# A change to a kernel

A Trainium2 kernel in raw Bass for eight cores. Each change is traced through the code before it is run; then its result is given, and at the end why.

## The inputs

From the reference program:

~~~python
kernel_name = 'mk_adaln_d1_jaxref_1024_45a2c3'
~~~

The reference program's inputs, by name, type and shape, before any split over the cores:

~~~text
L0_attn_X: float32 [8, 2048, 1024]
L0_attn_Wq: float32 [1024, 1024]
L0_attn_Wk: float32 [1024, 1024]
L0_attn_Wv: float32 [1024, 1024]
L0_attn_W_G: float32 [1024, 1024]
L0_attn_W_O: float32 [1024, 1024]
L0_ffn_W1: float32 [1024, 4096]
L0_ffn_b1: float32 [4096]
L0_ffn_quantum_phases: float32 [4096]
L0_ffn_quantum_weights_real: float32 [4096]
L0_ffn_quantum_weights_imag: float32 [4096]
L0_ffn_W2: float32 [4096, 1024]
L0_ffn_b2: float32 [1024]
L0_c: float32 [8, 1024]
L0_wmod: float32 [1024, 6144]
~~~

## The kernel

This version passes the check below. Parts that the changes do not touch are left out, as marked.

~~~python
import numpy as np
import ml_dtypes
from contextlib import ExitStack
import concourse.bass as bass
import concourse.mybir as mybir
from concourse.bass_utils import run_bass_kernel_spmd
F32 = mybir.dt.float32
BF16 = mybir.dt.bfloat16
AF = mybir.ActivationFunctionType
ALU = mybir.AluOpType
AX = mybir.AxisListType
S, D, H, DH = 2048, 1024, 8, 128
DFF = 4096
# ... lines 14 to 16 left out
PI_HI = float(np.float32(3.140625))
PI_LO = float(np.float32(np.pi - 3.140625))
GAMMAS = 1.0 - np.exp2(-5.0 - np.arange(8, dtype=np.float64))
GAMMA_C = [float(g ** 128) for g in GAMMAS]
# ... lines 21 to 27 stand in the diff
    cst["cols"] = np.concatenate(
        [np.stack([GAMMAS[h] ** (-n) for h in range(8)], axis=1),
         np.full((128, 1), 1e-5),
         np.stack([1e-6 * 128.0 * GAMMAS[h] ** (-2.0 * n) for h in range(8)], axis=1)],
        axis=1).astype(np.float32)
    return cst
STREAM = []
for _dk in range(8):
    STREAM += [("ca", _dk), ("sa", _dk)]
N_EARLY = len(STREAM)
STREAM += [("x", 4 + i) for i in range(12)]
N_X = len(STREAM)
# ... lines 40 to 52 stand in the diff
            behind[i] = last[s]
        count[s] += 1
        last[s] = i
    return slot, nth, behind
def row_slot_table():
    place = {}
    for k in range(8):
        place[("ga", k)] = k
# ... lines 61 to 70 stand in the diff
        count[slot] += 1
    return table
# ... lines 73 to 79 left out
def bank_table():
    order = [("hT", 0, dk) for dk in range(8)] + [("vg", 0, j) for j in range(16)]
    first = len(order)
    for t in range(NT):
# ... lines 84 to 87 left out
        for s in range(8):
# ... lines 89 to 93 left out
            if t > 0:
                order.append(("wo", t - 1, s))
            if t == 0:
                order += [("hT", 1, dk) for dk in HT_STEP[s]]
    for fk in range(32):
        if fk in TAIL_GT:
            order.append(("gT", 24 + TAIL_GT[fk]))
        order.append(("w1", 0, fk))
        if 10 <= fk < 18:
            order.append(("wo", 3, fk - 10))
    wide = order.index(("wo", 3, 7)) + 1
    for t in range(NT):
        if t > 0:
            order += [("w1", t, fk) for fk in range(32)]
        if t == 0:
            order += [("w2", 0, m) for m in range(8)]
# ... lines 110 to 113 left out
    for i, key in enumerate(order):
# ... lines 115 to 118 left out
def build_program():
    nc = bass.Bass("TRN2", target_bir_lowering=False)
    X_h = nc.dram_tensor("L0_attn_X", [S, D], F32, kind="ExternalInput").ap()
    Wq_h = nc.dram_tensor("Wq_by_head", [D, D], F32, kind="ExternalInput").ap()
    Wk_h = nc.dram_tensor("Wk_by_head", [D, D], F32, kind="ExternalInput").ap()
    Wv_h = nc.dram_tensor("L0_attn_Wv", [D, D], F32, kind="ExternalInput").ap()
    Wg_h = nc.dram_tensor("L0_attn_W_G", [D, D], F32, kind="ExternalInput").ap()
    Wo_h = nc.dram_tensor("L0_attn_W_O", [D, D], F32, kind="ExternalInput").ap()
    W1_h = nc.dram_tensor("L0_ffn_W1", [D, DFF], F32, kind="ExternalInput").ap()
    W2_h = nc.dram_tensor("L0_ffn_W2", [DFF, D], F32, kind="ExternalInput").ap()
    vec_h = nc.dram_tensor("vecs", [128, 128], F32, kind="ExternalInput").ap()
    b2_h = nc.dram_tensor("L0_ffn_b2", [1, D], F32, kind="ExternalInput").ap()
    c_h = nc.dram_tensor("c_row", [1, D], F32, kind="ExternalInput").ap()
    wmT_h = nc.dram_tensor("wmod_T", [6 * D, D], F32, kind="ExternalInput").ap()
    cst_h = {}
    for name, arr in host_constants().items():
        dt = BF16 if arr.dtype == ml_dtypes.bfloat16 else F32
        cst_h[name] = nc.dram_tensor(name, list(arr.shape), dt, kind="ExternalInput").ap()
    x2_h = nc.dram_tensor("x2_scratch", [S, D], F32).ap()
    out_h = nc.dram_tensor("OUT", [S, D], F32, kind="ExternalOutput").ap()
    BASE = 16512
    def at(name, off, shape, dtype=F32):
        return nc.alloc_sbuf_tensor_at(name, shape, dtype, offset=BASE + off)
# ... lines 142 to 146 left out
    wo = at("wo", 65536, [128, 8, 1024], BF16)
# ... lines 148 to 152 left out
    w2 = [at("w2q0", 81920, [128, 8, 1024], BF16), at("w2q1", 114688, [128, 8, 1024], BF16),
          at("w2q2", 98304, [128, 8, 1024], BF16), at("w2q3", 65536, [128, 8, 1024], BF16)]
# ... lines 155 to 160 stand in the diff
    mp = at("mp", A + 15360, [128, 8, 128], BF16)
    qring = [at(f"qring{i}", A + 17408 + 1024 * i, [128, 4, 128], BF16) for i in range(3)]
    kring = [at(f"kring{i}", A + 20480 + 1024 * i, [128, 4, 128], BF16) for i in range(2)]
    abuf = [at(f"abuf{i}", A + 23552 + 1024 * i, [128, 4, 128], BF16) for i in range(2)]
    ktm = [at(f"ktm{i}", A + 25600 + 1024 * i, [128, 4, 128], BF16) for i in range(2)]
    gated = [at(f"gated{i}", A + 27648 + 1024 * i, [128, 4, 128], BF16) for i in range(3)]
    mb = at("mb", A + 30720, [128, 3, 128], BF16)
    junk = at("junk", A + 31744, [128, 4, 128], BF16)
# ... lines 169 to 172 left out
    slots += [at(f"slot{4 + i}", A + 8192 + 4096 * i, [128, 1024]) for i in range(4)]
    rows = [at("row0", 194560, [128, 1024]), at("row1", 202752, [128, 1024]),
            at("row2", 106496, [128, 1024]), at("row3", 110592, [128, 1024])]
    rows += [at(f"row{4 + i}", 65536 + 4096 * i, [128, 1024]) for i in range(4)]
    rows += [at(f"row{8 + i}", 172032 + 4096 * i, [128, 1024]) for i in range(2)]
# ... lines 178 to 184 stand in the diff
    gbb2 = at("gbb2", 198656, [128, 1024])
    ga = at("ga", 198656, [128, 1024])
    u_b = [at(f"u{i}", 202752 + 1024 * i, [128, 512], BF16) for i in range(2)]
    t_b = [at(f"t{i}", 204800 + 2048 * i, [128, 512]) for i in range(2)]
    C = 208896
    id_bf = at("id_bf_sb", C, [128, 128], BF16)
    ones = at("ones_sb", C + 256, [128, 128])
# ... lines 192 to 196 left out
    cb_c = at("cb_c", C + 1472, [128, 8])
# ... lines 198 to 212 left out
    vmean = at("vmean", A + 31744, [128, 8, 8])
    gb_c = at("gb_c", C + 2496, [128, 8])
# ... lines 215 to 218 left out
    def hT_of(tt):
        return hbuf[tt % 2] if tt < 4 else hT0
# ... lines 221 to 223 left out
    with ExitStack() as ctx:
        def sem(name):
            return ctx.enter_context(nc.semaphore(name))
        psum = [ctx.enter_context(nc.psum_tensor(f"pb{i}", [128, 512], F32)) for i in range(8)]
        s_vecs = sem("s_vecs_loaded")
# ... lines 229 to 236 stand in the diff
        s_x0s = sem("s_x0_std_ready")
        s_x0n = sem("s_x0_normalised")
        s_h0 = sem("s_h0_modulated")
        s_ld = [sem(f"s_slot{i}_loaded") for i in range(8)]
        s_cons = sem("s_stream_item_used")
# ... lines 242 to 244 left out
        s_wvl = sem("s_wv_left_half_centred_dve")
        s_wva = sem("s_wv_left_half_centred_act")
        s_wvp = sem("s_wv_right_half_centred")
        s_lr = [sem(f"s_row{i}_loaded") for i in range(12)]
        s_col = sem("s_column_summed")
# ... lines 250 to 255 stand in the diff
        s_full = [sem(f"s_bank{i}_full") for i in range(8)]
        s_free = [sem(f"s_bank{i}_copied") for i in range(8)]
        s_qarg = sem("s_quantum_args")
        s_qsin = sem("s_quantum_sines")
        s_silu = sem("s_silu_done")
# ... lines 261 to 263 left out
        s_bcol = sem("s_second_mod_columns")
# ... lines 265 to 267 left out
        s_w2 = [sem(f"s_w2q{q}_loaded") for q in range(4)]
# ... lines 269 to 288 left out
        s_tr = [sem(f"s_hpre{c}_transposed") for c in range(4)]
# ... lines 290 to 302 left out
        with nc.Block("blk") as blk:
            @blk.sync
            def _(sync):
                def issue(key):
                    kind, k = key
                    i = ITEM[key]
                    dst = slots[slot_of[i]]
                    if kind in MODSEG:
                        src = wmT_h[MODSEG[kind] * 1024 + k * 128:MODSEG[kind] * 1024 + (k + 1) * 128, :]
                    elif kind == "x":
                        src = X_h[k * 128:(k + 1) * 128, :]
                    else:
                        for e in (2 * k, 2 * k + 1):
                            sync.wait_ge(s_st[e % 3], 16 * (e // 3 + 1))
                        src = x2_h[k * 128:(k + 1) * 128, :]
                    if i in behind:
                        sync.wait_ge(s_cons, behind[i] + 1)
                    sync.dma_start(dst[:, :], src).then_inc(s_ld[slot_of[i]], 16)
                def res_load(n):
                    e = n % 32
                    rows, cs = slice((e // 2) * 128, (e // 2 + 1) * 128), slice((e % 2) * 512, (e % 2 + 1) * 512)
                    if n >= 32:
                        sync.wait_ge(s_st[e % 3], 16 * (e // 3 + 1))
                        src = x2_h[rows, cs]
                    else:
                        src = X_h[rows, cs]
                    sync.dma_start(xres[n % 3][:, :], src).then_inc(s_xl[n % 3], 16)
                def res_store(n):
                    e = n % 32
                    rows, cs = slice((e // 2) * 128, (e // 2 + 1) * 128), slice((e % 2) * 512, (e % 2 + 1) * 512)
                    if n < 32:
                        wait_copied(sync, ("wo", e // 8, e % 8))
# ... lines 335 to 342 left out
                def transposed(tt):
                    for c in range(4):
                        last = ("x", 4 * tt + c) if tt < 4 else ("x2", 4 * (tt - 4) + c)
                        sync.wait_ge(s_cons, ITEM[last] + 1)
                        sync.dma_start_transpose(hT_of(tt)[:, :, c * 128:(c + 1) * 128], hpre[:, c, :]
# ... lines 348 to 356 stand in the diff
                for k in range(8):
                    if k == 4:
                        sync.wait_ge(s_x0n, 4)
                    sync.dma_start(wvf[k][:, :], Wv_h[k * 128:(k + 1) * 128, :]).then_inc(s_wvf[k], 16)
                for c in range(4):
                    issue(("x", 4 + c))
# ... lines 363 to 365 left out
                for c in range(4):
                    issue(("x", 8 + c))
# ... lines 368 to 371 left out
                for c in range(4):
                    issue(("x", 12 + c))
# ... lines 374 to 377 left out
                for i in range(4):
                    issue(("x2", i))
                for g in range(8):
# ... lines 381 to 390 stand in the diff
                        if t < 3 and m == 0:
                            wait_full(sync, ("w1", t, 31))
# ... lines 393 to 397 left out
            def _(gpsimd):
                def head_weights(h):
                    for dst, src in ((wq, Wq_h), (wk, Wk_h)):
                        gpsimd.dma_start(dst[:, h, :, :], src[h * 128:(h + 1) * 128, :]
                                         ).then_inc(s_wqk[h], 16)
                def centre_right(k):
                    gpsimd.wait_ge(s_vm, k + 1)
                    gpsimd.tensor_tensor(wv[:, k, 512:1024].rearrange("p (h d) -> p h d", h=4),
                                         wvf[k][:, 512:1024].rearrange("p (h d) -> p h d", h=4),
                                         vmean[:, k, 4:8].unsqueeze(2).to_broadcast([128, 4, 128]),
                                         ALU.add).then_inc(s_wvp, 1)
                def row_load(nm, k):
# ... lines 410 to 419 stand in the diff
                def wo_scale_pool(k):
                    slot, nth = row_of[("wo", k)]
                    gpsimd.wait_ge(s_lr[slot], 16 * (nth + 1))
                    gpsimd.tensor_tensor(wo[:, k, :], rows[slot][:, :], ga[:, :], ALU.mult).then_inc(s_wop, 1)
                def w1_block(q, dk):
# ... lines 425 to 435 stand in the diff
                gpsimd.wait_ge(s_keep, 16)
                gpsimd.wait_ge(s_cols, 16)
                for h in range(8):
                    op = gpsimd.tensor_scalar(maskg[:, h, :], keep[:, :], cols[:, h:h + 1], None, ALU.mult)
# ... lines 440 to 451 stand in the diff
                wait_full(gpsimd, ("hT", 1, 7))
                for k in (4, 5):
                    row_load("wo", k)
                wait_full(gpsimd, ("k", 7))
                for k in (6, 7):
                    row_load("wo", k)
                for k in range(4):
                    summed("ga", k)
                    row_load("wo", k)
                gpsimd.wait_ge(s_rowc, 2)
                for k in WO_POOL:
                    wo_scale_pool(k)
                gpsimd.wait_ge(s_wod, WO_DVE.index(0) + 1)
# ... lines 465 to 500 stand in the diff
                w2_quarter(2)
                w2_quarter(3)
            @blk.tensor
            def _(tensor):
                pos = [0]
                def take(key):
# ... lines 507 to 511 left out
                    return psum[b]
                def transposes_h(tt, dk):
                    p = take(("hT", tt, dk))
                    if dk == 0:
                        tensor.wait_ge(s_cons, ITEM[("x", 4 * tt + 3)] + 1)
# ... lines 517 to 519 left out
                    mm.then_inc(sem_full(("hT", tt, dk)), 1)
# ... lines 521 to 530 left out
                def first_vg(w):
                    js = range(8) if w == "g" else range(8, 16)
                    p = {}
                    for dk in range(8):
                        if w == "g":
# ... lines 536 to 545 stand in the diff
                            _, half, c = vg_kind(0, j)
                            if dk == 0:
                                p[j] = take(("vg", 0, j))
                            mm = tensor.matmul(p[j][:, :], hT0[:, dk, c * 128:(c + 1) * 128],
                                               wt[:, dk, half * 512:(half + 1) * 512],
                                               start=(dk == 0), stop=(dk == 7))
# ... lines 552 to 558 stand in the diff
                    for half in range(2):
                        tensor.matmul(psum[3 + half][:, :], ones[:, :], diag[i][:, 4 * half:4 * half + 4, :],
                                      start=True, stop=True).then_inc(s_rowf, 1)
                def vg(t, j):
                    w, half, c = vg_kind(t, j)
                    p = take(("vg", t, j))
                    wt = wv if w == "v" else wg
                    for dk in range(8):
# ... lines 567 to 571 left out
                        mm = tensor.matmul(p[:, :], hT_of(t)[:, dk, c * 128:(c + 1) * 128],
                                           wt[:, dk, half * 512:(half + 1) * 512],
# ... lines 574 to 584 left out
                def skt(n):
# ... lines 586 to 588 left out
                    if n == 0:
                        wait_copied(tensor, ("vg", 0, 11))
# ... lines 591 to 598 stand in the diff
                        mm = tensor.matmul(psum[3][:, c * 128:(c + 1) * 128], k[:, c, :], q[:, c, :],
                                           start=True, stop=True)
# ... lines 601 to 603 left out
                    for c in range(4):
                        mm = tensor.matmul(psum[4][:, c * 128:(c + 1) * 128], k[:, c, :], id_bf[:, :],
                                           start=True, stop=True)
                    mm.then_inc(s_ktp, 1)
                def kv(n):
# ... lines 609 to 618 left out
                    for c in range(4 if n < 24 else 3):
                        mm = tensor.matmul(psum[5][:, c * 128:(c + 1) * 128], ktm[n % 2][:, c, :],
                                           v_sb[:, c, h * 128:(h + 1) * 128], start=True, stop=True)
                    mm.then_inc(s_kv, 1)
                def av(n):
                    t, h = n // 8, n % 8
                    p = psum[6 + n % 2]
# ... lines 626 to 647 left out
                def out_proj(t, g):
                    c, half = g // 2, g % 2
                    p = take(("wo", t, g))
# ... lines 651 to 656 left out
                    for h in range(8):
                        mm = tensor.matmul(p[:, :], gT[t % 2][:, h, c * 128:(c + 1) * 128],
                                           wo[:, h, half * 512:(half + 1) * 512],
                                           start=(h == 0), stop=(h == 7))
                    mm.then_inc(sem_full(("wo", t, g)), 1)
                def tail(t, j):
# ... lines 663 to 666 left out
                    elif j == 1:
                        gated_T(n0 + 4)
                        kv(n0 + 7)
                    elif j == 3:
                        av(n0 + 7)
                        gated_T(n0 + 5)
                    elif j == 5:
                        gated_T(n0 + 6)
                    elif j == 9:
                        gated_T(n0 + 7)
                def w2_part(p, m, fks, first, last):
                    c, half = m // 2, m % 2
                    for fk in fks:
                        mm = tensor.matmul(p[:, :], act[:, fk, c * 128:(c + 1) * 128],
# ... lines 681 to 687 stand in the diff
                for t in range(NT):
# ... lines 689 to 698 stand in the diff
                        proj("q", wq, n)
# ... lines 700 to 712 left out
                for t in range(NT):
                    for fk in range(32):
                        if t == 0:
# ... lines 716 to 721 stand in the diff
                            if fk == 0:
# ... lines 723 to 725 left out
                        mm.then_inc(sem_full(("w1", t, fk)), 1)
                        if t == 0 and 10 <= fk < 18:
                            out_proj(3, fk - 10)
                            if fk == 17:
                                tensor.wait_ge(s_mask, 32)
# ... lines 731 to 736 stand in the diff
                            tensor.wait_ge(s_w2[q], 128)
# ... lines 738 to 740 left out
                        for m in range(8):
                            for q in (2, 3):
                                if m == 0:
                                    tensor.wait_ge(s_w2[q], 128)
                                    tensor.wait_ge(s_act, 8 * q + 8)
                                mm = w2_part(down[m], m, range(8 * q, 8 * q + 8), False, q == 3)
                            mm.then_inc(sem_full(("w2", 0, m)), 1)
                    else:
                        for m in range(8):
                            p = take(("w2", t, m))
# ... lines 751 to 754 left out
                            mm.then_inc(sem_full(("w2", t, m)), 1)
                assert pos[0] == len(order)
            @blk.scalar
            def _(scalar):
                def hT_copy(tt, dk):
                    key = ("hT", tt, dk)
                    wait_full(scalar, key)
                    scalar.activation(hT_of(tt)[:, dk, :], bank(key)[:, :], AF.Identity,
                                      bias=sa_c[:, dk:dk + 1], scale=ca_c[:, dk:dk + 1]
                                      ).then_inc(sem_copied(key), 1)
                def modulate(tt, dk):
                    sc, bi = (ca_c, sa_c) if tt < 4 else (cb_c, sb_c)
                    if dk == 0:
                        for c in range(4):
                            scalar.wait_ge(s_tr[c], 16 * (tt - 1))
                        if tt == 4:
                            scalar.wait_ge(s_bcol, 1)
                    scalar.activation(hT_of(tt)[:, dk, :], hT_of(tt)[:, dk, :], AF.Identity,
                                      bias=bi[:, dk:dk + 1], scale=sc[:, dk:dk + 1]).then_inc(s_h2, 1)
                def first_modulate(dk):
                    scalar.wait_ge(s_ca1, dk + 1)
                    scalar.wait_ge(s_cons, ITEM[("sa", dk)] + 1)
# ... lines 777 to 779 left out
                def centre_left(k):
# ... lines 781 to 784 left out
                    op.then_inc(s_wva, 1)
                def gate_copy(i, dst):
                    for half in range(2):
                        scalar.wait_ge(s_rowf, 2 * i + half + 1)
                        scalar.activation(dst[:, half * 512:(half + 1) * 512], psum[3 + half][:, :], AF.Copy
                                          ).then_inc(s_rowc, 1)
                def vg_copy(t, j):
                    w, half, c = vg_kind(t, j)
# ... lines 793 to 795 left out
                    scalar.activation(dst[:, c, half * 512:(half + 1) * 512], bank(key)[:, :],
                                      AF.Copy if w == "v" else AF.Silu).then_inc(sem_copied(key), 1)
# ... lines 798 to 839 left out
                def tail_before(t, j):
# ... lines 841 to 848 left out
                    elif j == 1:
                        gT_copy(n0 + 4)
                    elif j == 3:
# ... lines 852 to 855 left out
                    elif j == 5:
                        gT_copy(n0 + 6)
                    elif j == 9:
                        gT_copy(n0 + 7)
# ... lines 860 to 871 stand in the diff
                    scalar.activation(stdA[:, c:c + 1], mvA[:, c, 1:2], AF.Sqrt, bias=cols[:, 8:9]
                                      ).then_inc(s_x0s, 1)
                for dk in range(8):
# ... lines 875 to 890 stand in the diff
                        if t > 0:
# ... lines 892 to 899 stand in the diff
                        if t == 1 and j == 14:
# ... lines 901 to 924 left out
                for t in range(NT):
                    for fk in range(32):
# ... lines 927 to 932 stand in the diff
                        scalar.activation(u_b[n % 2][:, :], bank(key)[:, :], AF.Sin,
                                          bias=be_c[:, fk:fk + 1], scale=0.1).then_inc(s_sin, 1)
                        if t == 0:
                            tail_behind(3, fk)
# ... lines 937 to 942 left out
            def _(vector):
# ... lines 944 to 948 left out
                def loaded(key):
                    i = ITEM[key]
# ... lines 951 to 957 stand in the diff
                    after(vector.scalar_tensor_tensor(x[:, 64:96], b1, 0.1, th, ALU.mult, ALU.add))
                    after(vector.tensor_scalar(k, x, float(1.0 / np.pi), MAGIC, ALU.mult, ALU.add))
                    after(vector.tensor_scalar(k, k, MAGIC, None, ALU.subtract))
# ... lines 961 to 966 stand in the diff
                    after(vector.scalar_tensor_tensor(p, p, -2.0, p, ALU.mult, ALU.mult))
                    after(vector.tensor_scalar(sg, p, 1.0, None, ALU.add))
                    vector.tensor_copy(be_c[:, :], r[:, 64:96])
                def quantum_amplitude():
                    sc, sg = quant[:, 4, :], quant[:, 5, :]
                    wr, wi = vecs[:, 64:96], vecs[:, 96:128]
                    vector.wait_ge(s_qsin, 1)
                    after(vector.tensor_mul(sc[:, 0:64], sc[:, 0:64], sg[:, 0:64]))
# ... lines 975 to 978 left out
                    after(vector.tensor_mul(ap_c[:, :], sc[:, 0:32], sg[:, 64:96]))
# ... lines 980 to 989 left out
                def ln_normalise(b, srcs, used):
# ... lines 991 to 994 left out
                    for c in range(4):
                        if b == 3:
                            vector.wait_ge(s_tr[c], 16)
# ... lines 998 to 1002 left out
                def ln2_normalise(t, c):
                    i = 4 * t + c
                    vector.wait_ge(s_tr[c], 16 * (t + 2))
                    x = loaded(("x2", i))
                    vector.tensor_scalar(hpre[:, c, :], x[:, :], mv2[:, i, 0:1], rstd2[:, i:i + 1],
                                         ALU.subtract, ALU.mult).then_inc(s_cons, 1)
# ... lines 1009 to 1019 left out
                def first_columns(dk):
                    for name, dst in (("ca", ca_c), ("sa", sa_c)):
                        x = loaded((name, dk))
                        vector.scalar_tensor_tensor(x[:, :], x[:, :], 1.0, silu_r[:, :], ALU.mult, ALU.mult,
                                                    accum_out=dst[:, dk:dk + 1]).then_inc(s_cons, 1)
                    vector.wait_ge(s_cons, ITEM[("ca", dk)] + 1)
                    vector.tensor_scalar(ca_c[:, dk:dk + 1], ca_c[:, dk:dk + 1], 1.0, None, ALU.add
                                         ).then_inc(s_ca1, 1)
                def row_loaded(nm, k):
                    slot, nth = row_of[(nm, k)]
                    vector.wait_ge(s_lr[slot], 16 * (nth + 1))
                    return rows[slot]
                def mod_column(nm, k, dst):
                    x = row_loaded(nm, k)
                    vector.scalar_tensor_tensor(x[:, :], x[:, :], 1.0, silu_r[:, :], ALU.mult, ALU.mult,
                                                accum_out=dst[:, k:k + 1]).then_inc(s_col, 1)
                def clamp_column(nm, col, dg):
                    vector.wait_ge(s_col, COLUMN[(nm, 7)] + 1)
                    after(vector.tensor_scalar(sgn_c[:, :], col[:, :], 0.0, 0.5, ALU.is_ge, ALU.subtract))
                    after(vector.scalar_tensor_tensor(col[:, :], col[:, :], 2.0, sgn_c[:, :], ALU.mult, ALU.mult))
                    after(vector.tensor_scalar(col[:, :], col[:, :], 0.25, 2.0, ALU.max, ALU.mult))
                    after(vector.tensor_mul(col[:, :], sgn_c[:, :], col[:, :]))
                    vector.tensor_mul(dg[:, :, :], id_bf[:, :].unsqueeze(1).to_broadcast([128, 8, 128]),
                                      col[:, :].unsqueeze(2).to_broadcast([128, 8, 128])).then_inc(s_diag, 1)
                def wo_scale(k):
                    x = row_loaded("wo", k)
                    vector.tensor_mul(wo[:, k, :], x[:, :], ga[:, :]).then_inc(s_wod, 1)
# ... lines 1047 to 1052 left out
                def centre_left(k):
                    vector.wait_ge(s_vm, k + 1)
                    vector.tensor_add(wv[:, k, 0:512].rearrange("p (h d) -> p h d", h=4),
                                      wvf[k][:, 0:512].rearrange("p (h d) -> p h d", h=4),
                                      vmean[:, k, 0:4].unsqueeze(2).to_broadcast([128, 4, 128])
                                      ).then_inc(s_wvl, 1)
                def first_v_copy(j):
                    key = ("vg", 0, j)
                    _, half, c = vg_kind(0, j)
# ... lines 1062 to 1077 left out
                def states(n):
# ... lines 1079 to 1085 left out
                    for c in range(4 if t < 3 else 3):
# ... lines 1087 to 1090 left out
                        else:
                            src = mst[:, h, :] if c == 0 else ch[:, c - 1, :]
# ... lines 1093 to 1101 left out
                def gate(n):
# ... lines 1103 to 1107 left out
                    for c in range(4):
                        op = vector.scalar_tensor_tensor(gated[n % 3][:, c, :],
                                                         psum[6 + n % 2][:, c * 128:(c + 1) * 128],
# ... lines 1111 to 1114 left out
                def residual(t, g):
                    key, n = ("wo", t, g), 8 * t + g
# ... lines 1117 to 1125 left out
                def tail(t, j):
# ... lines 1127 to 1132 left out
                    elif j == 1:
                        states(n0 + 7)
                    elif j == 3:
# ... lines 1136 to 1138 left out
                def in_slots(t):
                    return lambda c: slots[slot_of[ITEM[("x", 4 * t + c)]]]
                first_stats(0)
                for c in range(1, 4):
# ... lines 1143 to 1159 stand in the diff
                vector.wait_ge(s_maskg, 1)
                for t in range(NT):
                    for j in range(16 if t > 0 else 0):
                        tail(t - 1, j)
                        if t == 1:
                            if 1 <= j <= 5:
                                mod_column("ga", j - 1, ga_c)
                            if j == 6:
                                for k in range(5, 8):
                                    mod_column("ga", k, ga_c)
                                clamp_column("ga", ga_c, diag[0])
                                ln_stats(from_stream(2))
                                vector.wait_ge(s_rowc, 2)
                                for k in WO_DVE:
                                    wo_scale(k)
                                ln_normalise(2, in_slots(2), s_cons)
                        if t == 2:
                            if j == 6:
                                ln_stats(from_stream(3))
# ... lines 1179 to 1195 stand in the diff
                        if s >= 1:
                            mask(n - 1)
# ... lines 1198 to 1204 left out
                        if t == 0 and s == 3:
                            ln_normalise(1, in_slots(1), s_cons)
# ... lines 1207 to 1217 stand in the diff
                    for fk in range(32):
                        key, n = ("w1", t, fk), 32 * t + fk
                        if t == 0:
                            tail(3, fk)
# ... lines 1222 to 1225 left out
                        vector.scalar_tensor_tensor(tb[:, :], u_b[n % 2][:, :], ap_c[:, fk:fk + 1],
                                                    bank(key)[:, :], ALU.mult, ALU.add
                                                    ).then_inc(sem_copied(key), 1)
                        wait_copied(vector, key)
                        vector.tensor_scalar(act[:, fk, :], tb[:, :], b1_c[:, fk:fk + 1], 0.0,
# ... lines 1231 to 1243 stand in the diff
                        vector.wait_ge(s_xl[n % 3], 16 * (n // 3 + 1))
                        vector.tensor_add(xr[:, :], xr[:, :], tb[:, :]).then_inc(s_outr, 1)
    return nc
_CACHED = {}
def kernel(**inputs):
# ... lines 1249 to 1252 left out
    cst = host_constants()
    def f32(k):
        return np.ascontiguousarray(np.asarray(inputs[k]))
    def columns(a, n):
        return np.asarray(a).reshape(n, 128).T
# ... lines 1258 to 1261 left out
    for k in ["Wq", "Wk"]:
        w = f32("L0_attn_" + k).reshape(8, 128, 8, 128).transpose(2, 1, 0, 3)
        base[k + "_by_head"] = np.ascontiguousarray(w).reshape(D, D)
    wm = f32("L0_wmod").reshape(D, 6, D)
    base["wmod_T"] = np.ascontiguousarray(wm.transpose(1, 2, 0)).reshape(6 * D, D)
    base["L0_ffn_b2"] = np.ascontiguousarray(f32("L0_ffn_b2").reshape(1, D))
    vec = [columns(inputs["L0_ffn_" + k], 32) for k in
           ["b1", "quantum_phases", "quantum_weights_real", "quantum_weights_imag"]]
    for k, v in cst.items():
        base[k] = np.ascontiguousarray(v)
    in_maps = []
    for b in range(8):
        m = dict(base)
        m["L0_attn_X"] = np.ascontiguousarray(X[b])
        m["c_row"] = np.ascontiguousarray(Cc[b].reshape(1, D))
        m["vecs"] = np.ascontiguousarray(np.concatenate(vec, axis=1).astype(np.float32))
        in_maps.append(m)
    res = run_bass_kernel_spmd(nc, in_maps, core_ids=list(range(8)))
    return np.stack([np.asarray(r["OUT"]) for r in res.results], axis=0)
~~~

## The check

Each version is built for the chip and then run in the instruction-level simulator with its race detector on. The run must end, and the outputs must be finite and agree with the reference within bounds. A version can fail by a data race, a semaphore race, a deadlock, NaN or inf, wrong values, a read of memory that it has not written, or a refusal by the build. The simulator fills memory that was never written with NaN and refuses most reads of bytes that still belong to an earlier tile.

## Change 1, to the kernel above

~~~diff
--- before.py
+++ after.py
@@ -21,7 +21,6 @@
 def host_constants():
     cst = {}
     cst["id_bf"] = np.eye(128, dtype=np.float32).astype(ml_dtypes.bfloat16)
-    cst["ones"] = np.ones((128, 128), np.float32)
     n = np.arange(128, dtype=np.float64)
     keep = (n[None, :] >= n[:, None])
     cst["keep"] = keep.astype(np.float32)
@@ -40,13 +39,12 @@
 STREAM += [("x2", i) for i in range(16)]
 ITEM = {key: i for i, key in enumerate(STREAM)}
 MODSEG = {"sa": 0, "ca": 1, "ga": 2, "sb": 3, "cb": 4, "gb": 5}
-COLUMN = {key: i for i, key in enumerate([(nm, k) for nm in ("ga", "sb", "cb", "gb") for k in range(8)]
-                                         + [("b2", 0)])}
+COLUMN = {key: i for i, key in enumerate([(nm, k) for nm in ("ga", "sb", "cb", "gb") for k in range(8)])}
 def stream_table():
     slot, nth, behind = [], [], {}
     count, last = [0] * 8, [None] * 8
     for i in range(len(STREAM)):
-        s = i % 8 if i < N_EARLY else (i - N_EARLY) % 4 if i < N_X + 4 else (i - N_X) % 2
+        s = i % 8 if i < N_EARLY else (i - N_EARLY) % 4 if i < N_X + 8 else (i - N_X) % 2
         slot.append(s)
         nth.append(count[s])
         if last[s] is not None:
@@ -61,10 +59,9 @@
         place[("wo", k)] = k if k < 4 else k + 4
     for nm in ("sb", "cb"):
         for k in range(8):
-            place[(nm, k)] = k % 2
+            place[(nm, k)] = (0, 1, 8, 9)[k % 4]
     for k in range(8):
-        place[("gb", k)] = k % 3
-    place[("b2", 0)] = 2
+        place[("gb", k)] = (2, 3, 0, 1, 0, 1, 8, 9)[k]
     table, count = {}, [0] * 12
     for key, slot in place.items():
         table[key] = (slot, count[slot])
@@ -155,6 +152,7 @@
     act = at("act", 131072, [128, 32, 512], BF16)
     A = 131072
     silu_r = at("silu_r", A, [128, 1024])
+    c_row = at("c_row_sb", A + 4096, [1, 1024])
     maskg = at("maskg", A + 4096, [128, 8, 128])
     mst = at("mst", A + 8192, [128, 8, 128])
     chain = [at(f"chain{i}", A + 12288 + 1536 * i, [128, 3, 128]) for i in range(2)]
@@ -178,7 +176,7 @@
     rows += [at(f"row{10 + i}", 163840 + 4096 * i, [128, 1024]) for i in range(2)]
     wvf = [at(f"wvf{k}", 65536 + 4096 * k if k < 4 else 98304 + 4096 * (k - 4), [128, 1024])
            for k in range(8)]
-    diag = [at("diag0", 77824, [128, 8, 128]), at("diag1", 110592, [128, 8, 128])]
+    diag = [at("diag0", 77824, [128, 8, 128]), at("diag1", 194560, [128, 8, 128])]
     xres = [at(f"xres{i}", 188416 + 2048 * i, [128, 512]) for i in range(3)]
     quant = at("quant", 188416, [128, 6, 96])
     gb = at("gb", 194560, [128, 1024])
@@ -229,8 +227,10 @@
         s_cols = sem("s_cols_loaded")
         s_keep = sem("s_keep_loaded")
         s_id = sem("s_identity_loaded")
-        s_ones = sem("s_ones_loaded")
+        s_ones = sem("s_ones_written")
+        s_b2 = sem("s_b2_loaded")
         s_crow = sem("s_c_row_loaded")
+        s_crm = sem("s_c_row_spread_mm")
         s_maskg = sem("s_maskg_built")
         s_x0 = [sem(f"s_x0_{c}_loaded") for c in range(4)]
         s_x0v = sem("s_x0_var_ready")
@@ -250,6 +250,7 @@
         s_diag = sem("s_gate_diagonal_ready")
         s_rowf = sem("s_gate_rows_mm")
         s_rowc = sem("s_gate_rows_copied")
+        s_gbb2 = sem("s_gated_b2_ready")
         s_wod = sem("s_wo_scaled_dve")
         s_wop = sem("s_wo_scaled_pool")
         s_v = sem("s_dve_chain")
@@ -348,9 +349,7 @@
                                                  ).then_inc(s_tr[c], 16)
                 def first_x(c):
                     sync.dma_start(x0[c][:, :], X_h[c * 128:(c + 1) * 128, :]).then_inc(s_x0[c], 16)
-                first_x(0)
-                sync.dma_start(silu_r[:, :], c_h.to_broadcast([128, D])).then_inc(s_crow, 16)
-                for c in range(1, 4):
+                for c in range(4):
                     first_x(c)
                 for key in STREAM[:N_EARLY]:
                     issue(key)
@@ -381,10 +380,12 @@
                     res_store(8 + g)
                 wait_full(sync, ("k", 23))
                 transposed(4)
+                for i in range(4, 8):
+                    issue(("x2", i))
                 for g in range(16):
                     res_store(16 + g)
                 for t in range(NT):
-                    if t < 3:
+                    if 1 <= t < 3:
                         for c in range(4):
                             issue(("x2", 4 * t + 4 + c))
                     for m in range(8):
@@ -410,10 +411,8 @@
                     slot, _ = row_of[(nm, k)]
                     if nm in MODSEG:
                         src = wmT_h[MODSEG[nm] * 1024 + k * 128:MODSEG[nm] * 1024 + (k + 1) * 128, :]
-                    elif nm == "wo":
+                    else:
                         src = Wo_h[k * 128:(k + 1) * 128, :]
-                    else:
-                        src = b2_h.to_broadcast([128, D])
                     gpsimd.dma_start(rows[slot][:, :], src).then_inc(s_lr[slot], 16)
                 def summed(nm, k):
                     gpsimd.wait_ge(s_col, COLUMN[(nm, k)] + 1)
@@ -425,11 +424,13 @@
                     gpsimd.dma_start(w1[q][:, dk, :],
                                      W1_h[dk * 128:(dk + 1) * 128, q * 1024:(q + 1) * 1024]
                                      ).then_inc(s_w1[q], 16)
+                def w2_block(q, f):
+                    fk = 8 * q + f
+                    gpsimd.dma_start(w2[q][:, f, :], W2_h[fk * 128:(fk + 1) * 128, :]).then_inc(s_w2[q], 16)
                 def w2_quarter(q):
                     for f in range(8):
-                        fk = 8 * q + f
-                        gpsimd.dma_start(w2[q][:, f, :], W2_h[fk * 128:(fk + 1) * 128, :]
-                                         ).then_inc(s_w2[q], 16)
+                        w2_block(q, f)
+                gpsimd.memset(ones[:, :], 1.0).then_inc(s_ones, 1)
                 gpsimd.wait_ge(s_x0[2], 16)
                 for dk in range(8):
                     gpsimd.dma_start(wg[:, dk, :], Wg_h[dk * 128:(dk + 1) * 128, :]).then_inc(s_wg[dk], 16)
@@ -440,12 +441,12 @@
                 op.then_inc(s_maskg, 1)
                 for k in range(8):
                     centre_right(k)
-                    if k in (3, 5, 7):
-                        head_weights((k - 3) // 2)
+                    if k in (1, 4, 6):
+                        head_weights(k // 2 - (k > 1))
                 for h in range(3, 8):
                     head_weights(h)
-                gpsimd.wait_ge(s_wvl, 4)
-                gpsimd.wait_ge(s_wva, 4)
+                gpsimd.wait_ge(s_wvl, 3)
+                gpsimd.wait_ge(s_wva, 5)
                 gpsimd.wait_ge(s_wvp, 8)
                 for k in range(8):
                     row_load("ga", k)
@@ -465,36 +466,49 @@
                 row_load("sb", 0)
                 gpsimd.wait_ge(s_wop, WO_POOL.index(1) + 1)
                 row_load("sb", 1)
-                for k in range(2, 8):
-                    summed("sb", k - 2)
+                def hpre_free(tt):
+                    for c in range(4):
+                        gpsimd.wait_ge(s_tr[c], 16 * (tt - 1))
+                hpre_free(2)
+                for k in range(2, 4):
+                    row_load("sb", k)
+                for k in range(4, 8):
+                    summed("sb", k - 4)
                     row_load("sb", k)
                 for k in range(8):
-                    summed("sb" if k < 2 else "cb", (k - 2) % 8)
+                    if k == 2:
+                        hpre_free(3)
+                    summed("sb" if k < 4 else "cb", k + 4 if k < 4 else k - 4)
                     row_load("cb", k)
-                summed("cb", 6)
-                row_load("gb", 0)
-                summed("cb", 7)
-                row_load("gb", 1)
                 wait_full(gpsimd, ("wo", 1, 7))
-                row_load("gb", 2)
-                for k in range(3, 8):
-                    summed("gb", k - 3)
+                for k in range(2):
                     row_load("gb", k)
-                summed("gb", 5)
-                row_load("b2", 0)
+                for k in range(2, 4):
+                    summed("cb", k + 2)
+                    row_load("gb", k)
                 wait_full(gpsimd, ("vg", 3, 7))
                 for dk in range(8):
                     w1_block(0, dk)
+                for k in range(4, 6):
+                    summed("gb", k - 2)
+                    row_load("gb", k)
                 wait_full(gpsimd, ("vg", 3, 15))
                 for dk in range(8):
                     w1_block(1, dk)
+                hpre_free(4)
+                for k in range(6, 8):
+                    row_load("gb", k)
+                gpsimd.dma_start(gbb2[:, :], b2_h.to_broadcast([128, D])).then_inc(s_b2, 16)
                 for h in range(8):
                     wait_full(gpsimd, ("q", 24 + h))
                     w1_block(2, h)
                     wait_full(gpsimd, ("k", 24 + h))
                     w1_block(3, h)
-                gpsimd.wait_ge(s_cons, ITEM[("x2", 3)] + 1)
-                w2_quarter(1)
+                for f in range(4):
+                    w2_block(1, f)
+                gpsimd.wait_ge(s_cons, ITEM[("x2", 7)] + 1)
+                for f in range(4, 8):
+                    w2_block(1, f)
                 gpsimd.wait_ge(s_gated, 32)
                 w2_quarter(0)
                 wait_full(gpsimd, ("wo", 3, 7))
@@ -536,10 +550,10 @@
                             tensor.wait_ge(s_h0, dk + 1)
                             tensor.wait_ge(s_wg[dk], 16)
                         else:
-                            if dk < 4:
+                            if dk < 3:
                                 tensor.wait_ge(s_wvl, dk + 1)
                             else:
-                                tensor.wait_ge(s_wva, dk - 3)
+                                tensor.wait_ge(s_wva, dk - 2)
                             tensor.wait_ge(s_wvp, dk + 1)
                         wt = wg if w == "g" else wv
                         for j in js:
@@ -552,7 +566,7 @@
                             if dk == 7:
                                 mm.then_inc(sem_full(("vg", 0, j)), 1)
                 def gate_rows(i):
-                    t = 1 if i == 0 else 3
+                    t = 1 if i == 0 else 4
                     tensor.wait_ge(s_diag, i + 1)
                     tensor.wait_ge(s_mask, 8 * t)
                     tensor.wait_ge(s_ktm, 8 * t)
@@ -591,8 +605,6 @@
                         wait_copied(tensor, ("vg", 0, 12))
                     if n == 8:
                         tensor.wait_ge(s_rowc, 2)
-                    if n == 24:
-                        tensor.wait_ge(s_rowc, 4)
                     if n > 0:
                         tensor.wait_ge(s_mask, n)
                     for c in range(4):
@@ -681,7 +693,13 @@
                                            w2[fk // 8][:, fk % 8, half * 512:(half + 1) * 512],
                                            start=(first and fk == fks[0]), stop=(last and fk == fks[-1]))
                     return mm
+                tensor.wait_ge(s_crow, 16)
+                tensor.wait_ge(s_ones, 1)
+                for half in range(2):
+                    tensor.matmul(psum[6 + half][:, :], ones[0:1, :], c_row[:, half * 512:(half + 1) * 512],
+                                  start=True, stop=True).then_inc(s_crm, 1)
                 tensor.wait_ge(s_id, 16)
+                tensor.wait_ge(s_silu, 2)
                 first_transposes()
                 first_vg("g")
                 first_vg("v")
@@ -689,10 +707,7 @@
                     for j in range(16 if t > 0 else 0):
                         tail(t - 1, j)
                         if t == 1 and j == 11:
-                            tensor.wait_ge(s_ones, 16)
                             gate_rows(0)
-                        if t == 3 and j == 12:
-                            gate_rows(1)
                         vg(t, j)
                     for s in range(8):
                         n = 8 * t + s
@@ -716,6 +731,8 @@
                             tail(3, fk)
                             if fk % 8 == 0:
                                 tensor.wait_ge(s_w1[fk // 8], 128)
+                            if fk == 9:
+                                gate_rows(1)
                         p = take(("w1", t, fk))
                         q, f = fk // 8, fk % 8
                         for dk in range(8):
@@ -731,6 +748,7 @@
                                 tensor.wait_ge(s_ktm, 32)
                                 tensor.wait_ge(s_m3, 32)
                                 tensor.wait_ge(s_gated, 32)
+                                tensor.wait_ge(s_rowc, 4)
                     if t == 0:
                         down = [take(("w2", 0, m)) for m in range(8)]
                         for q in (1, 0):
@@ -860,12 +878,15 @@
                 def tail_behind(t, j):
                     if j == 1:
                         m_cast(8 * t + 7)
+                scalar.dma_start(c_row[:, :], c_h).then_inc(s_crow, 16)
                 scalar.dma_start(cols[:, :], cst_h["cols"]).then_inc(s_cols, 16)
                 scalar.dma_start(id_bf[:, :], cst_h["id_bf"]).then_inc(s_id, 16)
                 scalar.dma_start(vecs[:, :], vec_h).then_inc(s_vecs, 16)
                 scalar.dma_start(keep[:, :], cst_h["keep"]).then_inc(s_keep, 16)
-                scalar.wait_ge(s_crow, 16)
-                scalar.activation(silu_r[:, :], silu_r[:, :], AF.Silu).then_inc(s_silu, 1)
+                for half in range(2):
+                    scalar.wait_ge(s_crm, half + 1)
+                    scalar.activation(silu_r[:, half * 512:(half + 1) * 512], psum[6 + half][:, :], AF.Silu
+                                      ).then_inc(s_silu, 1)
                 scalar.wait_ge(s_cols, 16)
                 for c in range(4):
                     scalar.wait_ge(s_x0v, c + 1)
@@ -875,16 +896,15 @@
                     wait_full(scalar, ("hT", 0, dk))
                     scalar.activation(hT0[:, dk, :], bank(("hT", 0, dk))[:, :], AF.Copy
                                       ).then_inc(sem_copied(("hT", 0, dk)), 1)
-                scalar.dma_start(ones[:, :], cst_h["ones"]).then_inc(s_ones, 16)
                 for dk in range(8):
                     first_modulate(dk)
-                    if dk == 5:
+                    if dk == 2:
                         scalar.wait_ge(s_qarg, 1)
                         scalar.activation(quant[:, 4, 0:64], quant[:, 2, 0:64], AF.Sin).then_inc(s_qsin, 1)
                         scalar.activation(dummy[:, 0:1], cols[:, 0:1], AF.Silu)
                 for j in range(8):
                     vg_copy(0, j)
-                for k in range(4, 8):
+                for k in range(3, 8):
                     centre_left(k)
                 for t in range(NT):
                     for j in range(16) if t > 0 else range(12, 16):
@@ -892,8 +912,6 @@
                             tail_before(t - 1, j)
                         if t == 1 and j == 11:
                             gate_copy(0, ga)
-                        if t == 3 and j == 12:
-                            gate_copy(1, gb)
                         vg_copy(t, j)
                         if t > 0:
                             tail_behind(t - 1, j)
@@ -927,6 +945,8 @@
                         key, n = ("w1", t, fk), 32 * t + fk
                         if t == 0:
                             tail_before(3, fk)
+                        if t == 0 and fk == 9:
+                            gate_copy(1, gb)
                         wait_full(scalar, key)
                         if n >= 2:
                             wait_copied(scalar, ("w1", (n - 2) // 32, (n - 2) % 32))
@@ -951,7 +971,7 @@
                     vector.wait_ge(s_ld[slot_of[i]], 16 * (nth_of[i] + 1))
                     return slots[slot_of[i]]
                 def quantum_args():
-                    x, k, r, p, sg = [quant[:, i, :] for i in (0, 1, 2, 3, 5)]
+                    x, k, r = [quant[:, i, :] for i in (0, 1, 2)]
                     th, b1 = vecs[:, 32:64], vecs[:, 0:32]
                     vector.tensor_copy(x[:, 0:32], th)
                     vector.tensor_scalar(x[:, 32:64], th, float(np.pi / 2), None, ALU.add)
@@ -961,6 +981,8 @@
                     after(vector.scalar_tensor_tensor(r, k, -PI_HI, x, ALU.mult, ALU.add))
                     after(vector.scalar_tensor_tensor(r, k, -PI_LO, r, ALU.mult, ALU.add))
                     vector.sem_inc(s_qarg, 1)
+                def quantum_signs():
+                    k, r, p, sg = [quant[:, i, :] for i in (1, 2, 3, 5)]
                     after(vector.tensor_scalar(p, k, 0.5, MAGIC, ALU.mult, ALU.add))
                     after(vector.tensor_scalar(p, p, MAGIC, None, ALU.subtract))
                     after(vector.scalar_tensor_tensor(p, p, -2.0, k, ALU.mult, ALU.add))
@@ -1143,17 +1165,19 @@
                     first_stats(c)
                     first_normalise(c - 1)
                 first_normalise(3)
-                vector.wait_ge(s_silu, 1)
+                vector.wait_ge(s_silu, 2)
                 for dk in range(8):
                     first_columns(dk)
-                    if dk == 4:
+                    if dk == 1:
                         vector.wait_ge(s_vecs, 16)
                         quantum_args()
-                    if dk == 6:
+                    if dk == 2:
+                        quantum_signs()
+                    if dk == 4:
                         quantum_amplitude()
                 for k in range(8):
                     wv_means(k)
-                    if 1 <= k <= 4:
+                    if 1 <= k <= 3:
                         centre_left(k - 1)
                 for j in range(8, 12):
                     first_v_copy(j)
@@ -1179,17 +1203,16 @@
                                 for k in range(4, 8):
                                     mod_column("sb", k, sb_c)
                                 ln_normalise(3, in_slots(3), s_cons)
-                                for k in range(4):
-                                    mod_column("cb", k, cb_c)
                         if t == 3 and j == 6:
+                            for k in range(4, 8):
+                                mod_column("cb", k, cb_c)
+                            vector.wait_ge(s_col, COLUMN[("cb", 7)] + 1)
+                            vector.tensor_scalar(cb_c[:, :], cb_c[:, :], 1.0, None, ALU.add
+                                                 ).then_inc(s_bcol, 1)
                             for c in range(4):
                                 ln2_normalise(0, c)
-                            for k in range(8):
+                            for k in range(4):
                                 mod_column("gb", k, gb_c)
-                            clamp_column("gb", gb_c, diag[1])
-                            b2 = row_loaded("b2", 0)
-                            vector.wait_ge(s_rowc, 4)
-                            vector.tensor_mul(gbb2[:, :], b2[:, :], gb[:, :]).then_inc(s_col, 1)
                     for s in range(8):
                         n = 8 * t + s
                         q_copy(n)
@@ -1207,11 +1230,9 @@
                         if t == 1 and s % 2 == 1:
                             mod_column("sb", s // 2, sb_c)
                         if t == 2 and s % 2 == 1:
-                            mod_column("cb", 4 + s // 2, cb_c)
-                        if t == 2 and s == 7:
-                            vector.wait_ge(s_col, COLUMN[("cb", 7)] + 1)
-                            vector.tensor_scalar(cb_c[:, :], cb_c[:, :], 1.0, None, ALU.add
-                                                 ).then_inc(s_bcol, 1)
+                            mod_column("cb", s // 2, cb_c)
+                        if t == 3 and s % 2 == 1:
+                            mod_column("gb", 4 + s // 2, gb_c)
                 for t in range(NT):
                     if t == 2:
                         ln2_reciprocal(3)
@@ -1231,13 +1252,23 @@
                                              ALU.add, ALU.max).then_inc(s_act, 1)
                         if t == 0 and 10 <= fk < 18:
                             residual(3, fk - 10)
-                        if t < 3 and fk in (20, 22, 24, 26):
+                        if t == 0 and fk == 4:
+                            clamp_column("gb", gb_c, diag[1])
+                        if t == 0 and 5 <= fk < 9:
+                            ln2_normalise(1, fk - 5)
+                        if t == 0 and fk == 20:
+                            vector.wait_ge(s_b2, 16)
+                            vector.wait_ge(s_rowc, 4)
+                            vector.tensor_mul(gbb2[:, :], gbb2[:, :], gb[:, :]).then_inc(s_gbb2, 1)
+                        if 1 <= t < 3 and fk in (20, 22, 24, 26):
                             ln2_normalise(t + 1, (fk - 20) // 2)
                     for m in range(8):
                         key, e = ("w2", t, m), 8 * t + m
                         n, cs = 32 + e, slice((m % 2) * 512, (m % 2 + 1) * 512)
                         tb, xr = t_b[m % 2], xres[n % 3]
                         wait_full(vector, key)
+                        if e == 0:
+                            vector.wait_ge(s_gbb2, 1)
                         vector.tensor_mul(tb[:, :], bank(key)[:, :], gb[:, cs]).then_inc(sem_copied(key), 1)
                         wait_copied(vector, key)
                         after(vector.tensor_add(tb[:, :], tb[:, :], gbb2[:, cs]))
~~~

### Trace

1. The hunks, in order.
- Host: the constant `ones` goes. `COLUMN` loses `b2`, leaving 32 keys.
- `stream_table`: x2 items 0..7 use slots 0..3, later ones slots 0 and 1.
- `row_slot_table`: sb/cb use rows 0,1,8,9; gb uses 2,3,0,1,0,1,8,9; b2 has no row.
- SBUF: `c_row` at A+4096, `diag1` at 194560.
- Semaphores: `s_b2`, `s_crm`, `s_gbb2` are new; `s_ones` is now compute-incremented.
- Sync: the `silu_r` broadcast is removed; x2 4..7 are issued earlier.
- Pool: memset of `ones`, moved head weights, new row loads with `hpre_free`, b2 loaded into `gbb2`, w2 quarter 1 split.
- Tensor: matmuls spread `c_row` into banks 6 and 7; the wv split is 3/5; `gate_rows(1)` moves to fk 9.
- Scalar: `c_row` load, Silu from PSUM, `gate_copy(1)` at fk 9.
- Vector: quantum work split, column sums, clamp and `ln2_normalise(1)` moved.

2. Slots. N_EARLY is 16 and N_X is 28. x2 0..3 are items 28..31 on slots 0..3; x2 4..7 are items 32..35 on slots 0..3; x2 8 is item 36 on slot 0 behind item 32. x2 4 waits `s_cons` 29, which x2 0's normalise at t 3, j 6 satisfies. Its stores e = 8 and 9 precede it on sync as `res_store(8 + g)`. At t 1, x2 10 waits for x2 8, consumed at fk 20, whose `s_tr` threshold of 64 would come from the transpose at t 0. The body after `wait_full(sync, ("w1", t, 31))` is left out. No cycle shows in the printed lines. The addresses of slots 0..3 are left out, so whether w2 quarter 1's low half avoids slots 2 and 3 cannot be settled.

3. Rows. Row 0 takes ga0, wo0, sb0, sb4, cb0, cb4, gb2, gb4, matching Pool's load order. gb2 waits `summed("cb", 4)` and gb4 waits `summed("gb", 2)`. Row 8 takes wo4, sb2, sb6, cb2, cb6, gb6. Rows 8 and 9 (172032..180224) appear, from the new `hpre_free` waits, to share bytes with `hpre`, whose declaration is left out. `hpre_free(2)`, `(3)` and `(4)` wait `s_tr` 16, 32 and 48, the levels after transposes 2, 3 and 4. sb6/sb7 are summed before `ln_normalise(3)`, cb6/cb7 before `ln2_normalise(0)`, and gb6/gb7 before `ln2_normalise(1)` at fk 5..8. These reuses close.

4. Columns. Vector sums ga, sb, cb, gb, each 0..7 in order, so `s_col` 32 means gb7 is done. The clamp at fk 4 waits exactly 32. `s_bcol` now precedes `ln2_normalise(0)` at t 3, j 6, so `modulate(4)`, which needs transpose 4, gains no cycle.

5. Is `diag1` at 194560 safe, given that `gb` starts there too? Row 0's last tenant gb4 is summed before the clamp writes. `gate_rows(1)` half 0 reads `diag[1][:, 0:4, :]`, bytes 194560..196607, and raises `s_rowf` to 3. `gate_copy` then overwrites exactly those bytes after waiting for 3; half 1 waits for 4. Each overwrite follows its own read, so this closes.

6. Banks 3 and 4 at fk 9: `gate_rows` with t = 4 waits `s_mask` 32 and `s_ktm` 32. Scalar copies at its own fk 9 before `wait_full`. Tensor waits `s_rowc` 4 at fk 17, before the wider bank use. The removed n == 24 wait served the old position. The clamp needs only w1 0..4, so no cycle forms.

7. b2: its DMA into 198656 follows `wait_full(gpsimd, ("wo", 1, 7))`, so ga's uses in scaling wo are over. Vector waits `s_b2` 16 and `s_rowc` 4 before the product, and `s_gbb2` 1 before the first w2 use. This closes.

8. Early compute. `centre_left` on vector covers k 0..2 and scalar 3..7; Pool's counts 3 and 5 and tensor's `dk - 2` agree. Head weights at k 1, 4, 6 give h 0, 1, 2. `quantum_args` at dk 1 precedes the sine at scalar dk 2; the amplitude at vector dk 4 waits after that, with no loop.

9. The spread of `c_row`. `ones[0:1, :]` and `c_row[:, ...]` both have one partition, giving a [128, 512] fp32 output, one bank each. `s_ones` and `s_crow` precede the reads. `s_silu` reaches 2 and tensor waits for it before its transposes reuse banks. As an arithmetic operation this is legal.

10. Who else owns the bytes of `c_row`? `c_row = at("c_row_sb", A + 4096, [1, 1024])` is 4096 bytes on partition 0. `maskg = at("maskg", A + 4096, [128, 8, 128])` is fp32 by the default of `at`, also 4096 bytes per partition. They coincide exactly on partition 0. For the passing version this region had no such early tenant: `silu_r` ends at A+4096 and slots 4..7 start at A+8192.

11. What orders the `maskg` write after the `c_row` read? Pool's stream is printed in full here: memset `ones`, wait `s_x0[2]` 16, eight wg DMAs, `gpsimd.wait_ge(s_keep, 16)`, `gpsimd.wait_ge(s_cols, 16)`, then eight `tensor_scalar(maskg[:, h, :], ...)`. `s_x0[2]` comes from sync's `first_x(2)`, which waits for nothing. `s_cols` and `s_keep` come from scalar DMAs issued after the `c_row` DMA, with no wait between.

12. Could queue order rescue it? The Trainium skill's DMA page states that completion is not FIFO per issuing engine. Even with `c_row` landed, tensor's two matmuls wait on `s_crow` and `s_ones` and signal only `s_crm`; Pool waits on neither `s_crm` nor `s_silu`. The memset orders Pool before tensor, the wrong direction. Thus the matmul read of partition 0 of `c_row` is unordered with Pool's write of `maskg`. h 0 covers columns 0..127 and h 7 covers 896..1023, so all of `c_row` is hit. Pool can reach this as soon as x0 2, cols and keep arrive, near the time of the matmuls.

13. The other moved accesses close or rest on unprinted addresses. The unordered pair in steps 11 and 12 exists on every schedule and lies at the very start of the run, before any output. Wrong silu values could follow from it, but the race detector should meet the unordered overlap first. The forecast is a data race on the bytes shared by `c_row` and `maskg`.

Verdict before the run: it fails with a data race (chance of passing: 8 in 100).

### Result

The version failed with a data race.

~~~text
RaceCondition: Single-core race (core 0)
WRITE(maskg_68) without proper synchronization with prior op READ(c_row_sb_67) which is PE instruction #1, but this WRITE is only synchronized with PE instructions through #0.
Prior Instruction I-860 :  PE Matmult out=[dt.float32@pb6_set:[[512, 128], [1, 512]]] in=[dt.float32@c_row_sb_67_set:[[1024, 1], [1, 512]], dt.float32@ones_sb_131_set:[[128, 1], [1, 128]]] start_tensor_calc=True stop_tensor_calc=True tile_size=(32, 128) tile_position=(0, 0)  update:S[s_c_row_spread_mm]++1
Current Instruction I-643 :  PL TensorScalarPtr out=[dt.float32@maskg_68_set:[[1024, 128], [1, 128]]] in=[dt.float32@keep_sb_142_set:[[128, 128], [1, 128]], dt.float32@cols_sb_133_set:[[17, 128], [1, 1]]] op0=AluOpType.mult reverse0=False op1=AluOpType.bypass reverse1=False apply_transpose=False is_tensor_scalar_addr=False is_scalar_tensor_tensor=False is_tensor_tensor_scan=False negate_second_output=False 
~~~

## Trying a fix

Steps 10 to 12 found this. Write `maskg_68` is Pool's I-643, the h 0 `tensor_scalar`; read `c_row_sb_67` is I-860, PE #1 on `pb6`, raising `s_c_row_spread_mm`. Pool lacks a wait for count 2, which also covers the `pb7` read and, transitively, the `s_crow` load.

~~~diff
--- before.py
+++ after.py
@@ -435,4 +435,5 @@
                 for dk in range(8):
                     gpsimd.dma_start(wg[:, dk, :], Wg_h[dk * 128:(dk + 1) * 128, :]).then_inc(s_wg[dk], 16)
+                gpsimd.wait_ge(s_crm, 2)
                 gpsimd.wait_ge(s_keep, 16)
                 gpsimd.wait_ge(s_cols, 16)
~~~

Both matmuls that read `c_row` raise `s_crm` by 1, so a count of 2 orders the reads and the load before every `maskg` write. They need only `s_crow` and the memset of `ones`, which Pool issues before this wait, so no cycle forms. The remaining risk is a hidden second race: row 1 against `u_b`, rows 8 and 9 against `hpre`, or the early w2 blocks against slots whose addresses are left out. Chance of passing: 82 in 100.

The patched version passed the check.

The run confirms that the missing wait was the fault, and the check found no second one. It was not run on a chip. The patch cures the race and keeps the whole change; it gives up overlap of the spread matmuls with building `maskg` and Pool's later work. The same wait directly before the `maskg` loop would also do. "the h 0 `tensor_scalar`" is inferred, since the message prints no offset. The forecast's risks at `hpre` and the slots rested on left-out lines.

## Why change 1 failed

The deciding rule comes from the code and the message: bytes may be reused only when the next write is ordered after every earlier read and write of them, here by a wait, directly or through a chain of waits. A wait that orders the new writer's engine before the reader does not serve.

A run on a chip can go wrong: the Trainium skill calls unsynchronised concurrent access by engines a real hazard, and overwritten `c_row` gives wrong modulation. How often this happens on a chip: not run.

Before the change `maskg` stood at this place, but there was no `c_row`; `silu_r` was loaded directly by broadcast.

The trace in hindsight. Steps 10 to 12 decided it. The message confirms the matmul read against the `maskg` write.

Step 6 is false in "The clamp needs only w1 0..4": `clamp_column` also waits `s_col` 32, and vector has run `tail(3, 0)` to `tail(3, 4)` by then. All of that is asked for before fk 9, so its no-cycle finding holds.

Step 2 left slots 0..3 open and step 3 guessed the place of `hpre`, both on left-out lines. The patched version keeps those lines; its pass shows only that the simulator found no fault there, and it does not show the addresses.

To carry over. When a change adds a short-lived buffer at a fixed offset, list every tensor sharing those bytes and find what orders the next write after every earlier access to them: across engines, a wait in the next writer's stream that follows those accesses directly or through a chain of waits; a wait running from that writer to the reader orders the wrong direction.
